# A change to a kernel

A Trainium2 kernel in raw Bass. Each change is traced through the code before it is run; then its result is given, and at the end why.

## The inputs

From the reference program:

~~~python
kernel_name = 'mk_cond_resid_d4_seqx_r2_d2f28e'
~~~

The reference program's inputs, by name, type and shape:

~~~text
x: float32 [8, 512, 512]
itok_B_1_98: int32 [8]
itok_B_0_7: int32 [8]
fside_BxSxS_0: float32 [8, 512, 512]
itok_B_18_1004: int32 [8]
itok_B_0_30: int32 [8]
L0_cond_T: float32 [100, 512, 512]
L1_cond_weight: float32 [8, 512, 512]
L1_cond_bias: float32 [8, 512]
L2_cond_Wq: float32 [512, 512]
L2_cond_bq: float32 [512]
L2_cond_Wk: float32 [512, 512]
L2_cond_bk: float32 [512]
L2_cond_Wv: float32 [512, 512]
L2_cond_bv: float32 [512]
L2_cond_Wo: float32 [512, 512]
L2_cond_bo: float32 [512]
L2_cond_b_prev: float32 [1, 1, 512]
L2_cond_b_self: float32 [1, 1, 512]
L3_cond_W: float32 [32, 512, 512]
L3_cond_b: float32 [32, 512]
~~~

## The kernel

This version passes the check below. Parts that the changes do not touch are left out, as marked.

~~~python
from contextlib import ExitStack
import concourse.bass as bass
from concourse import mybir
F32 = mybir.dt.float32
F32R = mybir.dt.float32r
I32 = mybir.dt.int32
ALU = mybir.AluOpType
ACT = mybir.ActivationFunctionType
AX = mybir.AxisListType
P = 128
B = 8
D = 512
C = D // P
DH = 32
G = 4
HG = P // DH
SCALE = float(DH) ** -0.5
MASKED = -1e30
ROW_MASK = 3 * DH
ROW_MAX = 3 * DH + 1
K_MAX = 3 * DH + 1
K_ALL = 3 * DH + 2
RAW_SETUP = 4
RAW_L0 = 3
RAW_BODY = 6
# ... lines 26 to 32 stand in the diff
    with ExitStack() as ctx:
        def sb(name, shape, dt=F32):
            return ctx.enter_context(nc.sbuf_tensor(name, shape, dt))
        def sem(name):
            return ctx.enter_context(nc.semaphore(name))
        wq_s = sb("wq_s", [P, 2, C, D], F32R)
        wk_s = sb("wk_s", [P, 2, C, D], F32R)
        wv_s = sb("wv_s", [P, 2, C, D], F32R)
        wo_s = sb("wo_s", [P, 2, C, D], F32R)
        kst = sb("kst", [P, 2, HG, D], F32R)
        qst = sb("qst", [P, 2, HG, D], F32R)
        x1h, x1l = kst[:, 0], qst[:, 0]
        ts_s = sb("ts_s", [P, 2, C, D], F32R)
        x2_s = sb("x2_s", [P, 2, C, D], F32R)
        at_s = sb("at_s", [P, 2, C, D], F32R)
        xres = sb("xres", [P, C, D])
        wblk = sb("wblk", [P, 2, 2, D], F32R)
        raw = sb("raw", [P, C, D])
        v_sb = sb("v_sb", [P, C, D])
        probs = sb("probs", [P, 2, 2, D])
        q_f = sb("q_f", [P, D])
        q_hi = sb("q_hi", [P, D], F32R)
# ... lines 55 to 64 stand in the diff
        cst = sb("cst", [P, 2 * P + DH])
        ident, blocks, ones = cst[:, 0:P], cst[:, P:2 * P], cst[:, 2 * P:]
        bcol = sb("bcol", [P, 7, C])
        BQ, BKSELF, BK, BV, BO, B1, B3 = range(7)
        bvec = sb("bvec", [P, 2, C])
        bvs = sb("bvs", [P, 2, C, 2], F32R)
        idx = sb("idx", [1, 3, B], I32)
        len_i = sb("len_i", [B, 1], I32)
        len_f = sb("len_f", [B, 1])
        masks = nc.dram_tensor("masks", (B + 1, D), F32, kind="Internal").ap()
        gb = [ctx.enter_context(nc.psum_tensor(f"gb{n}", [P, D], F32)) for n in range(2)]
        sc = [ctx.enter_context(nc.psum_tensor(f"sc{n}", [P, 2, D], F32)) for n in range(2)]
        pv = ctx.enter_context(nc.psum_tensor("pv", [P, D], F32))
        dn = ctx.enter_context(nc.psum_tensor("dn", [P, D], F32))
        consts_in, mask_made, mask_kept = sem("consts_in"), sem("mask_made"), sem("mask_kept")
        w_hi, w_lo = sem("w_hi"), sem("w_lo")
        bias_mm, bias_ready = sem("bias_mm"), sem("bias_ready")
        raw_in = [sem(f"raw_in{s}") for s in range(C)]
        w1_hi, w1_lo = sem("w1_hi"), sem("w1_lo")
        xb_hi, xb_lo = sem("xb_hi"), sem("xb_lo")
        w3_hi, w3_lo = sem("w3_hi"), sem("w3_lo")
        t_hi, t_lo = sem("t_hi"), sem("t_lo")
        sq_hi, sq_lo = sem("sq_hi"), sem("sq_lo")
        gemm_ready = sem("gemm_ready")
        x1_sum, x1_hi, x1_lo = sem("x1_sum"), sem("x1_hi"), sem("x1_lo")
        x2_part, x2_sum, x2_hi, x2_lo = sem("x2_part"), sem("x2_sum"), sem("x2_hi"), sem("x2_lo")
        x3_sum, x3_hi, x3_lo = sem("x3_sum"), sem("x3_hi"), sem("x3_lo")
        out_ready, out_kept = sem("out_ready"), sem("out_kept")
        b1_in, b3_in = sem("b1_in"), sem("b3_in")
        q_ready, qhi_ready, q_split = sem("q_ready"), sem("qhi_ready"), sem("q_split")
        prod_ready, vself_ready, v_ready = sem("prod_ready"), sem("vself_ready"), sem("v_ready")
        khi_ready, k_split = sem("khi_ready"), sem("k_split")
        qst_in = [sem(f"qst_in{s}") for s in range(2)]
        kst_in = [sem(f"kst_in{s}") for s in range(2)]
        s_ready, red_ready = sem("s_ready"), sem("red_ready")
        mxrep_ready, mt_ready = sem("mxrep_ready"), sem("mt_ready")
        ss_ready, nself_ready = sem("ss_ready"), sem("nself_ready")
# ... lines 102 to 108 stand in the diff
                eng.wait_ge(s, value)
        def units(i):
            return UNITS_L0 + UNITS_BODY * i
        def raws(i):
            return RAW_SETUP + RAW_L0 + RAW_BODY * i
        def raw_shared(w, n):
            return n, w + 1
        def raw_l0(i, n):
            return n % C, (RAW_SETUP if isinstance(i, int) and i == 0 else raws(i - 1) + 2) + n // C + 1
        def raw_w1(i, m):
            return m, raws(i) + 1
        def raw_seq(i, kc):
            return kc, raws(i) + 2
        def raw_w3(i, m, last):
            return m, raws(i) + (3 if last else RAW_BODY)
        def q_filled(i, g):
            return 16 * ((2 * i + g // 2 + 1) * 3 * HG + i + 1)
        def k_filled(i, g):
            return 16 * ((2 * i + g // 2 + 1) * 3 * HG + 2 * (i + 1))
        def cols(m):
            return slice(P * m, P * m + P)
        block = ctx.enter_context(nc.Block())
        @block.sync
        def _(sp):
            def flat(src):
                return src.rearrange("a p n -> (a p) n")
            def load(src, slot_count, used, value):
                slot, _ = slot_count
                wait(sp, used, value)
                sp.dma_start(raw[:, slot], src).then_inc(raw_in[slot], 16)
            for dst, src in ((cst[:, :], consts), (bvec[:, 0, :], b_self), (bvec[:, 1, :], b_prev),
                             (bcol[:, BQ], bq), (bcol[:, BKSELF], bk), (bcol[:, BK], bk),
                             (bcol[:, BV], bv), (bcol[:, BO], bo),
                             (idx[0:1, 0, :], steps), (idx[0:1, 1, :], subjects), (idx[0:1, 2, :], cats),
                             (len_i[:, :], lengths), (xres[0:B, 0, :], iota)):
                sp.dma_start(dst, src).then_inc(consts_in, 16)
            def index(which, i, least, most):
                return sp.value_load(idx[0:1, which, bass.ds(i, 1)], min_val=least, max_val=most)
            def load_t(i, used, value):
                t = index(0, i, 1, 100) - 1
                for n in range(C):
                    load(flat(Tt[bass.ds(t, 1), n]), raw_l0(i, n), used, value + n + 1)
            def load_x(i):
                for n in range(C, 3 * C):
                    m = (n - C) // 2
                    src = flat((x_blk if n % 2 == 0 else xT)[bass.ds(i, 1), m])
                    if n < 2 * C:
                        load(src, raw_l0(i, n), t_lo, C * i + n - C + 1)
                    else:
                        load(src, raw_l0(i, n), (xb_lo, x1_lo)[n % 2], C * i + m - 2 + 1)
            def load_w1(i):
                s = index(1, i, 0, 7)
                wait(sp, x2_part, C * i)
                sp.dma_start(bcol[:, B1], flat(b1[bass.ds(s, 1)])).then_inc(b1_in, 16)
                for m in range(C):
                    if isinstance(i, int) and i == 0:
                        load(flat(w1_blk[bass.ds(s, 1), m]), raw_w1(i, m), (xb_lo, x1_lo)[m % 2], 2 + m // 2 + 1)
# ... lines 166 to 172 stand in the diff
            def fill_row(stack, row, s, source, filled):
                sp.dma_start(stack[row:row + 1, s].bitcast(F32),
                             source.rearrange("a (o n) -> a o n", o=1).to_broadcast([1, HG, D])).then_inc(filled, 16)
# ... lines 176 to 210 stand in the diff
                for m in range(C):
                    used, value = ((sq_lo, C * i + m + 1) if last
                                   else ((xb_lo, x1_lo)[m % 2], C * (i + 1) + 2 + m // 2 + 1))
                    load(flat(w3_blk[bass.ds(c, 1), m]), raw_w3(i, m, last), used, value)
# ... lines 215 to 220 stand in the diff
                for n in range(C):
                    load(src[n], raw_shared(w, n), w_lo, 1 + C * (w - 1) + n + 1 if w else 0)
            sp.wait_ge(consts_in, 13 * 16)
            load_t(0, w_lo, 1 + 3 * C)
            sp.wait_ge(mask_made, 3)
            sp.dma_start(masks[0:B, :], xres[0:B, 1, :]).then_inc(mask_kept, 16)
# ... lines 227 to 232 stand in the diff
                body(i, False)
            body(B - 1, True)
            sp.wait_ge(out_kept, 16 * C * B)
        @block.tensor
        def _(pe):
            def product(dst, lhs, rhs, start, stop):
# ... lines 239 to 248 stand in the diff
                if kc == 0:
                    pe.wait_ge(xb_lo, C * i + m + 1)
                if m == 0:
                    pe.wait_ge(t_lo, C * i + kc + 1)
                chunk(m, kc, lambda h: wblk[:, m % 2, h, cols(kc)], lambda h: ts_s[:, h, kc],
                      before[m] if m < 2 else (x1_sum, C * i + m - 1))
            def l1(i, m, kc):
                if kc == 0:
                    pe.wait_ge(w1_lo, C * i + m + 1)
                if m == 0:
                    pe.wait_ge(x1_lo, C * i + kc + 1)
                first = isinstance(i, int) and i == 0
                chunk(m, kc, lambda h: wblk[:, m % 2, h, cols(kc)], lambda h: (x1h, x1l)[h][:, kc],
                      (x2_part, C * i + m - 1) if m >= 2 else
                      (x1_sum, m + 3) if first else (out_ready, C * (i - 1) + m + 3))
            def projection(i, g, m, kc):
                if g == 0 and m == UNIT_Q:
# ... lines 266 to 301 stand in the diff
                mm.then_inc(s_ready, 1)
            def body(i, last):
                for m in range(C):
                    for kc in range(C):
                        l1(i, m, kc)
                for m in range(C):
                    for kc in range(C):
                        projection(i, 0, m, kc)
                for m in range(C):
                    for kc in range(C):
# ... lines 312 to 318 stand in the diff
                        elif not last:
                            l0(i + 1, n // C, n % C, before_l0)
                    pe.wait_ge(qst_in[slot], q_filled(i, g))
                    pe.wait_ge(kst_in[slot], k_filled(i, g))
                    for t in range(TILES):
# ... lines 324 to 329 stand in the diff
                                   lambda j: kst[0:K_MAX, slot, h0 + j, :])
# ... lines 331 to 337 stand in the diff
                    pe.wait_ge(mxrep_ready, group + 1)
                    for c in range(C):
                        mm = pe.transpose(pv[:, cols(c)], mx_rep[:, cols(c)], ident)
                    mm.then_inc(mt_ready, 1)
                    for n in range(11, 16):
                        beside(n)
                    def prob_scores(t):
                        c, h0 = t // 2, 2 * (t % 2)
                        score_tile(t, lambda j: kst[0:K_ALL, slot, h0 + j, cols(c)],
                                   lambda j: qst[0:K_ALL, slot, h0 + j, :])
                    pe.wait_ge(negm_in, 16 * (group + 1))
                    pe.wait_ge(nself_ready, group + 1)
                    if g == 0:
                        pe.wait_ge(v_ready, C * i + C)
                    for t in range(2):
                        pe.wait_ge(red_ready, TILES * group + TILES - 1 + t)
                        prob_scores(t)
                    for t in range(TILES):
# ... lines 356 to 373 stand in the diff
                    for kc in range(C):
                        mm = product(gb[n][:, 2 * m:2 * m + 2], lambda h: w[:, h, kc, cols(m)],
                                     lambda h: bvs[:, h, kc], kc == 0, kc == C - 1)
                mm.then_inc(bias_mm, 1)
            for m in range(C):
                for kc in range(C):
                    l0(0, m, kc, ((bias_ready, 1), (bias_ready, 3)))
            pe.wait_ge(w_lo, 1 + 4 * C)
            pe.wait_ge(consts_in, 13 * 16)
            body(0, False)
            with pe.Fori(1, B - 1) as i:
                body(i, False)
            body(B - 1, True)
        @block.scalar
        def _(act):
            def hi(dst, slot_count, ready):
# ... lines 390 to 405 stand in the diff
                    hi(wblk[:, m % 2, 0], raw_w1(i, m), w1_hi)
                for kc in range(2):
                    hi(ts_s[:, 0, kc], raw_seq(i, kc), sq_hi)
                for m in range(2, C):
                    act.wait_ge(gemm_ready, units(i) + U_L1 + m - 1)
# ... lines 411 to 437 stand in the diff
                        act.activation(probs[:, t % 2], sc[t % 2][:, :, :], ACT.Exp, scale=SCALE
                                       ).then_inc(probs_ready, 1)
# ... lines 440 to 449 stand in the diff
            for w, dst in enumerate((wq_s, wk_s, wv_s, wo_s)):
                for kc in range(C):
                    hi(dst[:, 0, kc], raw_shared(w, kc), w_hi)
            for kc in range(C):
                hi(ts_s[:, 0, kc], raw_l0(0, kc), t_hi)
            for m in range(C):
                if m >= 2:
                    act.wait_ge(gemm_ready, m - 1)
                hi(wblk[:, m % 2, 0], raw_l0(0, C + 2 * m), xb_hi)
            body(0, False)
            with act.Fori(1, B - 1) as i:
                body(i, False)
            body(B - 1, True)
        @block.gpsimd
        def _(pool):
# ... lines 465 to 470 stand in the diff
                for kc in range(2):
                    lo(ts_s[:, 1, kc], ts_s[:, 0, kc], kc, sq_hi, C * i + kc + 1, sq_lo)
                for m in range(2, C):
# ... lines 474 to 489 stand in the diff
            body(B - 1, True)
        @block.vector
        def _(dve):
            def lo(dst, hi_part, slot, hi_ready, count, ready):
                dve.wait_ge(hi_ready, count)
                dve.tensor_tensor(dst, raw[:, slot], hi_part.bitcast(F32), ALU.subtract).then_inc(ready, 1)
            def split(src, hi_part, lo_part, summed, hi_ready, lo_ready, count):
                dve.wait_ge(summed, count)
                dve.tensor_copy(hi_part, src).then_inc(hi_ready, 1)
                dve.wait_ge(hi_ready, count)
# ... lines 500 to 507 stand in the diff
                dve.wait_ge(gemm_ready, unit + m + 1)
                dve.tensor_tensor(raw[:, slot], gb[m % 2][:, :], raw[:, slot], ALU.add).then_inc(x1_sum, 1)
                split(raw[:, slot], x1h[:, m], x1l[:, m], x1_sum, x1_hi, x1_lo, C * i + m + 1)
            def sum_x2(i, m):
                dve.wait_ge(gemm_ready, units(i) + U_L1 + m + 1)
                dve.scalar_tensor_tensor(out=xres[:, m], in0=gb[m % 2][:, :], scalar=bcol[:, B1, m:m + 1],
                                         in1=x1h[:, m].bitcast(F32), op0=ALU.add, op1=ALU.add).then_inc(x2_part, 1)
# ... lines 515 to 527 stand in the diff
                dve.scalar_tensor_tensor(out=q_f[:, :], in0=gb[UNIT_KSELF % 2][:, :], scalar=bcol[:, BKSELF, g:g + 1],
                                         in1=q_f[:, :], op0=ALU.add, op1=ALU.mult).then_inc(prod_ready, 1)
            def split_k(i, g):
                dve.wait_ge(khi_ready, G * i + g + 1)
# ... lines 532 to 550 stand in the diff
                dve.tensor_scalar(at_s[:, 0, g], num[:, :], bcol[:, BV, g:g + 1], None, ALU.add).then_inc(at_hi, 1)
                dve.wait_ge(at_hi, group + 1)
                dve.scalar_tensor_tensor(out=at_s[:, 1, g], in0=num[:, :], scalar=bcol[:, BV, g:g + 1],
                                         in1=at_s[:, 0, g].bitcast(F32), op0=ALU.add, op1=ALU.subtract
                                         ).then_inc(at_lo, 1)
            def body(i, last):
                dve.wait_ge(b1_in, 16 * (i + 1))
# ... lines 558 to 613 stand in the diff
            dve.wait_ge(consts_in, 13 * 16)
            dve.tensor_copy(len_f[:, :], len_i[:, :]).then_inc(mask_made, 1)
            dve.memset(xres[0:1, 2, :], 1.0).then_inc(mask_made, 1)
            dve.wait_ge(mask_made, 2)
            dve.tensor_scalar(xres[0:B, 1, :], xres[0:B, 0, :], len_f[:, 0:1], MASKED, ALU.is_ge, ALU.mult
                              ).then_inc(mask_made, 1)
            dve.wait_ge(w_hi, 1)
            dve.tensor_tensor(bvs[:, 1], bvec[:, :, :].rearrange("p v c -> p c v"), bvs[:, 0].bitcast(F32),
                              ALU.subtract).then_inc(w_lo, 1)
            for w, dst in enumerate((wq_s, wk_s, wv_s, wo_s)):
                for kc in range(C):
                    lo(dst[:, 1, kc], dst[:, 0, kc], kc, w_hi, 1 + C * w + kc + 1, w_lo)
                if w == 1:
                    for n, which, vec in ((0, BQ, 0), (1, BKSELF, 0), (1, BK, 1)):
                        dve.wait_ge(bias_mm, n + 1)
                        dve.tensor_tensor(bcol[:, which], gb[n][:, 0:2 * C].rearrange("p (c v) -> p v c", v=2)[:, vec],
# ... lines 630 to 643 stand in the diff
                body(i, False)
            body(B - 1, True)
def kernel(**inputs):
    import numpy as np
    import concourse.bacc as bacc
    from concourse.bass_utils import run_bass_kernel_spmd
    def arr(name):
        return np.asarray(inputs[name])
    def stationary(w):
        n = w.shape[0]
        return w.reshape(n, C, P, C, P).transpose(0, 3, 2, 1, 4).reshape(n, C, P, D)
    def transposed(w):
        return w.transpose(0, 2, 1).reshape(w.shape[0], C, P, D)
    def column(b):
        return b.reshape(-1, C, P).transpose(0, 2, 1)
    x, weight = arr("x"), arr("L1_cond_weight")
    consts = np.concatenate([np.eye(P), np.kron(np.eye(HG), np.ones((DH, DH))), np.ones((P, DH))], 1)
    data = {
        "x_blk": stationary(x), "xT": transposed(x), "Tt": transposed(arr("L0_cond_T")),
        "w1_blk": stationary(weight.transpose(0, 2, 1)), "b1": column(arr("L1_cond_bias")),
        "seqT": transposed(arr("fside_BxSxS_0")),
# ... lines 665 to 685 left out
~~~

## The check

Each version is built for the chip and then run in the instruction-level simulator with its race detector on. The run must end, and the outputs must be finite and agree with the reference within bounds. A version can fail by a data race, a semaphore race, a deadlock, NaN or inf, wrong values, a read of memory that it has not written, or a refusal by the build. The simulator fills memory that was never written with NaN and refuses most reads of bytes that still belong to an earlier tile.

## Change 1, to the kernel above

~~~diff
--- before.py
+++ after.py
@@ -26,7 +26,7 @@
 UNITS_L0 = C
 UNITS_BODY = 9 * C
 U_L1, U_PROJ0, U_V, U_PROJ, U_L0 = 0, C, 2 * C, 3 * C, 6 * C
-UNIT_Q, UNIT_KSELF, UNIT_VSELF, UNIT_K = range(4)
+UNIT_Q, UNIT_K, UNIT_KSELF, UNIT_VSELF = range(4)
 TILES = 2 * C
 def build(nc, x_blk, xT, Tt, w1_blk, b1, seqT, wq, wk, wv, wo, bq, bk, bv, bo, b_prev, b_self,
           w3_blk, b3, steps, subjects, lengths, cats, consts, iota, out):
@@ -55,10 +55,10 @@
         q_lo = sb("q_lo", [P, D], F32R)
         k_hi = sb("k_hi", [P, D], F32R)
         k_lo = sb("k_lo", [P, D], F32R)
-        mx_rep = k_lo[:, :].bitcast(F32)
         vself = sb("vself", [P, 2, D])
         nself = sb("nself", [P, D])
         negm = sb("negm", [P, D], F32R)
+        mx_rep = negm[:, :].bitcast(F32)
         num = sb("num", [P, D])
         den = sb("den", [P, D])
         mx = sb("mx", [P, C, HG])
@@ -102,7 +102,8 @@
         negm_ready, negm_in = sem("negm_ready"), sem("negm_in")
         arg_ready, eself_ready, wself_ready = sem("arg_ready"), sem("eself_ready"), sem("wself_ready")
         probs_ready, probs_used = sem("probs_ready"), sem("probs_used")
-        den_ready, fin_read = sem("den_ready"), sem("fin_read")
+        taken = sem("taken")
+        den_ready, num_ready = sem("den_ready"), sem("num_ready")
         recip_ready, norm_ready, at_hi, at_lo = sem("recip_ready"), sem("norm_ready"), sem("at_hi"), sem("at_lo")
         def wait(eng, s, value):
             if not (isinstance(value, int) and value <= 0):
@@ -166,7 +167,7 @@
                     else:
                         load(flat(w1_blk[bass.ds(s, 1), m]), raw_w1(i, m), w3_lo, C * (i - 1) + m + 1)
             def fill(stack, s, parts, filled):
-                for n, part in enumerate(parts):
+                for n, part in parts:
                     for h in range(HG):
                         sp.dma_start(stack[DH * n:DH * n + DH, s, h].bitcast(F32),
                                      part[DH * h:DH * h + DH, :].bitcast(F32)).then_inc(filled, 16)
@@ -176,35 +177,32 @@
             def fill_q(i, g):
                 s = g % 2
                 sp.wait_ge(q_split, G * i + g + 1)
-                fill(qst, s, (q_hi, q_lo, q_hi), qst_in[s])
                 if g < 2:
                     fill_row(qst, ROW_MASK, s, masks[B:B + 1, :], qst_in[s])
+                fill(qst, s, ((0, q_hi), (1, q_lo), (2, q_hi)), qst_in[s])
             def fill_k(i, g):
                 s = g % 2
-                sp.wait_ge(k_split, G * i + g + 1)
-                fill(kst, s, (k_hi, k_hi, k_lo), kst_in[s])
                 if g < 2:
                     fill_row(kst, ROW_MASK, s, masks[bass.ds(i, 1), :], kst_in[s])
                     fill_row(kst, ROW_MAX, s, masks[B:B + 1, :], kst_in[s])
-            def fill_max(i, g):
-                sp.wait_ge(negm_ready, G * i + g + 1)
-                sp.dma_start(qst[ROW_MAX:ROW_MAX + 1, g % 2].bitcast(F32), negm[0:P:DH, :].bitcast(F32)
-                             ).then_inc(negm_in, 16)
+                sp.wait_ge(khi_ready, G * i + g + 1)
+                fill(kst, s, ((0, k_hi), (1, k_hi)), kst_in[s])
+                sp.wait_ge(k_split, G * i + g + 1)
+                fill(kst, s, ((2, k_lo),), kst_in[s])
+            def load_seq(i, kc):
+                load(flat(seqT[bass.ds(i, 1), kc]), raw_seq(i, kc), w1_lo, C * i + kc + 1)
             def body(i, last):
-                for kc in range(C):
-                    load(flat(seqT[bass.ds(i, 1), kc]), raw_seq(i, kc), w1_lo, C * i + kc + 1)
+                for kc in range(2, C):
+                    load_seq(i, kc)
                 fill_q(i, 0)
                 fill_k(i, 0)
                 if not last:
                     load_t(i + 1, sq_lo, C * i)
-                for g in range(G):
-                    if g < G - 1:
-                        fill_q(i, g + 1)
-                    elif not last:
-                        load_x(i + 1)
-                    fill_max(i, g)
-                    if g < G - 1:
-                        fill_k(i, g + 1)
+                for g in range(1, G):
+                    fill_q(i, g)
+                    fill_k(i, g)
+                if not last:
+                    load_x(i + 1)
                 c = index(2, i, 0, 31)
                 wait(sp, out_ready, C * i)
                 sp.dma_start(bcol[:, B3], flat(b3[bass.ds(c, 1)])).then_inc(b3_in, 16)
@@ -215,6 +213,9 @@
                 if not last:
                     load_w1(i + 1)
                 for m in range(C):
+                    if m == C - 1 and not last:
+                        load_seq(i + 1, 0)
+                        load_seq(i + 1, 1)
                     sp.wait_ge(out_ready, C * i + m + 1)
                     sp.dma_start(flat(out[bass.ds(i, 1), m]), xres[:, m]).then_inc(out_kept, 16)
             for w, src in enumerate((wq, wk, wv, wo)):
@@ -227,6 +228,8 @@
             sp.dma_start(masks[B:B + 1, :], xres[0:1, 2, :]).then_inc(mask_kept, 16)
             load_x(0)
             load_w1(0)
+            load_seq(0, 0)
+            load_seq(0, 1)
             sp.wait_ge(mask_kept, 32)
             body(0, False)
             with sp.Fori(1, B - 1) as i:
@@ -239,10 +242,10 @@
                 pe.matmul(dst, lhs(0), rhs(0), start=start, stop=False)
                 pe.matmul(dst, lhs(0), rhs(1), start=False, stop=False)
                 return pe.matmul(dst, lhs(1), rhs(0), start=False, stop=stop)
-            def chunk(m, kc, lhs, rhs, emptied):
+            def chunk(m, kc, lhs, rhs, emptied, bank=None):
                 if kc == 0:
                     wait(pe, *emptied)
-                last = product(gb[m % 2][:, :], lhs, rhs, kc == 0, kc == C - 1)
+                last = product(gb[m % 2][:, :] if bank is None else bank, lhs, rhs, kc == 0, kc == C - 1)
                 if kc == C - 1:
                     last.then_inc(gemm_ready, 1)
             def l0(i, m, kc, before):
@@ -266,36 +269,39 @@
                     pe.wait_ge(sq_lo, C * i + kc + 1)
                 if g == 0 and m == UNIT_K:
                     pe.wait_ge(x2_lo, C * i + kc + 1)
-                w = (wq_s, wk_s, wv_s, wk_s)[m]
+                w = (wq_s, wk_s, wk_s, wv_s)[m]
                 rhs = x2_s if m == UNIT_K else ts_s
                 if m < 2:
                     emptied = ((x2_part, C * i + m + 3) if g == 0 else (v_ready, C * i + m + 3) if g == 1
-                               else ((vself_ready, k_split)[m], G * i + g))
+                               else ((prod_ready, vself_ready)[m], G * i + g))
                 else:
-                    emptied = (q_ready, prod_ready)[m % 2], G * i + g + 1
+                    emptied = (qhi_ready, k_split)[m % 2], G * i + g + 1
                 chunk(m, kc, lambda h: w[:, h, kc, cols(g)], lambda h: rhs[:, h, kc], emptied)
             def values(i, m, kc):
                 chunk(m, kc, lambda h: x2_s[:, h, kc, cols(m)], lambda h: wv_s[:, h, kc],
-                      (v_ready, C * i + m - 1) if m >= 2 else ((vself_ready, k_split)[m], G * i + 1))
+                      (v_ready, C * i + m - 1) if m >= 2 else ((prod_ready, vself_ready)[m], G * i + 1))
             def l2_out(i, last, m, kc):
                 if m == 0:
                     pe.wait_ge(at_lo, G * i + kc + 1)
                 chunk(m, kc, lambda h: wo_s[:, h, kc, cols(m)], lambda h: at_s[:, h, kc],
-                      (x3_sum, C * i + m - 1) if m >= 2 else
-                      ((vself_ready, k_split)[m], G * i + G) if last else (x1_sum, C * (i + 1) + m + 3))
+                      (probs_ready, TILES * G * (i + 1)) if m == 2 else (x3_sum, C * i + 2) if m == 3 else
+                      ((prod_ready, vself_ready)[m], G * i + G) if last else (x1_sum, C * (i + 1) + m + 3),
+                      sc[0][:, 0] if m == 2 else None)
             def l3(i, m, kc):
                 if kc == 0:
                     pe.wait_ge(w3_lo, C * i + m + 1)
                 if m == 0:
                     pe.wait_ge(x3_lo, C * i + kc + 1)
                 chunk(m, kc, lambda h: wblk[:, m % 2, h, cols(kc)], lambda h: x2_s[:, h, kc],
-                      (out_ready, C * i + m - 1) if m >= 2 else (x3_sum, C * i + m + 3))
-            def in_turns(step):
-                for m, kc in [(m, kc) for m in (0, 1) for kc in range(C - 1)] + [(0, C - 1), (1, C - 1)]:
+                      (out_ready, C * i + m - 1) if m >= 2 else (x3_sum, C * i + (1, 4)[m]))
+            def out_order(step):
+                for m, kc in ([(m, kc) for m in range(C - 1) for kc in range(C - 1)]
+                              + [(m, C - 1) for m in range(C - 1)] + [(C - 1, kc) for kc in range(C)]):
                     step(m, kc)
-                for m in range(2, C):
-                    for kc in range(C):
-                        step(m, kc)
+            def l3_order(step):
+                for m, kc in ([(0, 0), (0, 1), (0, 2), (1, 0), (1, 1), (0, 3), (1, 2), (1, 3)]
+                              + [(m, kc) for m in range(2, C) for kc in range(C)]):
+                    step(m, kc)
             def score_tile(t, lhs, rhs):
                 for j in range(2):
                     mm = pe.matmul(sc[t % 2][:, j], lhs(j), rhs(j), start=True, stop=True)
@@ -312,7 +318,7 @@
                         values(i, m, kc)
                 for g in range(G):
                     slot, group = g % 2, G * i + g
-                    before_l0 = ((vself_ready, G * i + G), (k_split, G * i + G))
+                    before_l0 = ((prod_ready, G * i + G), (vself_ready, G * i + G))
                     def beside(n):
                         if g < G - 1:
                             projection(i, g + 1, n // C, n % C)
@@ -324,6 +330,8 @@
                         c, h0 = t // 2, 2 * (t % 2)
                         if t < 2:
                             wait(pe, probs_ready, TILES * group - 1 + t)
+                            if g == 0:
+                                wait(pe, x3_sum, C * i)
                         else:
                             pe.wait_ge(red_ready, TILES * group + t - 1)
                         score_tile(t, lambda j: qst[0:K_MAX, slot, h0 + j, cols(c)],
@@ -331,7 +339,7 @@
                         beside(t)
                         if t == C - 1:
                             pe.wait_ge(prod_ready, group + 1)
-                            wait(pe, fin_read, group)
+                            wait(pe, taken, group)
                             pe.matmul(dn[:, :], blocks, q_f[:, :], start=True, stop=True).then_inc(ss_ready, 1)
                     for n in range(8, 11):
                         beside(n)
@@ -356,18 +364,18 @@
                         c, h0 = t // 2, 2 * (t % 2)
                         pe.wait_ge(probs_ready, TILES * group + t + 1)
                         for j in range(2):
-                            h = h0 + j
-                            rows = slice(DH * h, DH * h + DH)
-                            feats = slice(P * g + DH * h, P * g + DH * h + DH)
-                            pe.matmul(pv[rows, :], v_sb[:, c, feats], probs[:, t % 2, j], start=(c == 0),
-                                      stop=(c == C - 1), tile_position=(0, DH * h))
-                            mm = pe.matmul(dn[rows, :], ones, probs[:, t % 2, j], start=(c == 0),
-                                           stop=(c == C - 1), tile_position=(0, DH * h))
+                            row = DH * (h0 + j)
+                            pe.matmul(pv[row:row + DH, :], v_sb[:, c, P * g + row:P * g + row + DH], probs[:, t % 2, j],
+                                      start=(c == 0), stop=(c == C - 1), tile_position=(0, row))
+                        for j in range(2):
+                            row = (DH * (h0 + j) + P // 2) % P
+                            mm = pe.matmul(dn[row:row + DH, :], ones, probs[:, t % 2, j], start=(c == 0),
+                                           stop=(c == C - 1), tile_position=(0, row))
                         mm.then_inc(probs_used, 1)
                         if t + 2 < TILES:
                             prob_scores(t + 2)
-                in_turns(lambda m, kc: l2_out(i, last, m, kc))
-                in_turns(lambda m, kc: l3(i, m, kc))
+                out_order(lambda m, kc: l2_out(i, last, m, kc))
+                l3_order(lambda m, kc: l3(i, m, kc))
             pe.wait_ge(w_lo, 1 + 2 * C)
             for n, w in enumerate((wq_s, wk_s)):
                 for m in range(C):
@@ -390,16 +398,25 @@
                 slot, count = slot_count
                 act.wait_ge(raw_in[slot], 16 * count)
                 act.activation(dst, raw[:, slot], ACT.Copy).then_inc(ready, 1)
-            def project_q(i, g, first):
-                act.wait_ge(gemm_ready, units(i) + first + UNIT_Q + 1)
-                act.activation(q_f[:, :], gb[UNIT_Q % 2][:, :], ACT.Identity, bias=bcol[:, BQ, g:g + 1]
-                               ).then_inc(q_ready, 1)
-            def project_vk(i, g, first):
+            def evacuate(dst, i, unit, bias, ready):
+                act.wait_ge(gemm_ready, units(i) + unit + 1)
+                act.activation(dst, gb[unit % 2][:, :], ACT.Identity, bias=bias).then_inc(ready, 1)
+            def project_qk(i, g, first):
+                evacuate(q_f[:, :], i, first + UNIT_Q, bcol[:, BQ, g:g + 1], q_ready)
+                evacuate(q_hi[:, :], i, first + UNIT_Q, bcol[:, BQ, g:g + 1], qhi_ready)
+                evacuate(k_hi[:, :], i, first + UNIT_K, bcol[:, BK, g:g + 1], khi_ready)
+            def project_v(i, g, first):
                 act.wait_ge(gemm_ready, units(i) + first + UNIT_VSELF + 1)
+                wait(act, num_ready, G * i + g - 1)
                 act.activation(vself[:, g % 2], gb[UNIT_VSELF % 2][:, :], ACT.Copy).then_inc(vself_ready, 1)
-                act.wait_ge(gemm_ready, units(i) + first + UNIT_K + 1)
-                act.activation(k_hi[:, :], gb[UNIT_K % 2][:, :], ACT.Identity, bias=bcol[:, BK, g:g + 1]
-                               ).then_inc(khi_ready, 1)
+            def take_results(i, g):
+                group = G * i + g
+                act.wait_ge(probs_used, TILES * group + TILES)
+                wait(act, at_lo, group)
+                half = P // 2
+                act.activation(den[0:half, :], dn[half:P, :], ACT.Copy)
+                act.activation(den[half:P, :], dn[0:half, :], ACT.Copy)
+                act.activation(num[:, :], pv[:, :], ACT.Copy).then_inc(taken, 1)
             def body(i, last):
                 for m in range(2):
                     act.wait_ge(gemm_ready, units(i) - 2 + m + 1)
@@ -411,27 +428,29 @@
                     hi(wblk[:, m % 2, 0], raw_w1(i, m), w1_hi)
                 for kc in range(2, C):
                     hi(ts_s[:, 0, kc], raw_seq(i, kc), sq_hi)
-                project_q(i, 0, U_PROJ0)
-                project_vk(i, 0, U_PROJ0)
+                project_qk(i, 0, U_PROJ0)
+                project_v(i, 0, U_PROJ0)
                 for m in range(C):
                     act.wait_ge(gemm_ready, units(i) + U_V + m + 1)
                     act.activation(v_sb[:, m], gb[m % 2][:, :], ACT.Copy).then_inc(v_ready, 1)
                 for g in range(G):
                     group, first = G * i + g, U_PROJ + C * g
+                    if g:
+                        take_results(i, g - 1)
                     act.wait_ge(ss_ready, group + 1)
+                    wait(act, den_ready, group)
                     act.activation(nself[:, :], dn[:, :], ACT.Copy, scale=-1.0).then_inc(nself_ready, 1)
                     if g < G - 1:
-                        project_q(i, g + 1, first)
-                        project_vk(i, g + 1, first)
-                    if g == G - 2 and not last:
-                        for kc in range(C):
-                            hi(ts_s[:, 0, kc], raw_l0(i + 1, kc), t_hi)
-                        for m in range(2):
-                            hi(wblk[:, m % 2, 0], raw_l0(i + 1, C + 2 * m), xb_hi)
-                    if g == G - 1 and not last:
+                        project_qk(i, g + 1, first)
+                    elif not last:
                         for m in range(2, C):
                             act.wait_ge(gemm_ready, units(i) + U_L0 + m - 1)
                             hi(wblk[:, m % 2, 0], raw_l0(i + 1, C + 2 * m), xb_hi)
+                    act.wait_ge(negm_ready, group + 1)
+                    act.dma_start(qst[ROW_MAX:ROW_MAX + 1, g % 2].bitcast(F32), negm[0:P:DH, :].bitcast(F32)
+                                  ).then_inc(negm_in, 16)
+                    if g < G - 1:
+                        project_v(i, g + 1, first)
                     for t in range(TILES):
                         act.wait_ge(s_ready, 2 * TILES * group + TILES + t + 1)
                         wait(act, probs_used, TILES * group + t - 1)
@@ -440,10 +459,22 @@
                         if t == 1:
                             act.wait_ge(arg_ready, group + 1)
                             act.activation(nself[:, :], nself[:, :], ACT.Exp, scale=SCALE).then_inc(eself_ready, 1)
-                for m in range(C):
-                    act.wait_ge(gemm_ready, units(i) + (
-                        (U_L1 + m + 3 if last else U_L0 + m + 3) if m < 2
-                        else U_L0 + (C if last else 2 * C) + m - 1))
+                        if g == G - 2 and not last:
+                            if t < C:
+                                hi(ts_s[:, 0, t], raw_l0(i + 1, t), t_hi)
+                            elif t >= TILES - 2:
+                                m = t - TILES + 2
+                                hi(wblk[:, m % 2, 0], raw_l0(i + 1, C + 2 * m), xb_hi)
+                take_results(i, G - 1)
+                u_out = U_L0 + (0 if last else C)
+                for m in range(2):
+                    act.wait_ge(gemm_ready, units(i) + (U_L1 + m + 3 if last else U_L0 + m + 3))
+                    hi(wblk[:, m % 2, 0], raw_w3(i, m, last), w3_hi)
+                for m in range(C):
+                    act.wait_ge(x3_sum, C * i + m + 1)
+                    act.activation(x2_s[:, 0, m], xres[:, m], ACT.Copy).then_inc(x3_hi, 1)
+                for m in range(2, C):
+                    act.wait_ge(gemm_ready, units(i) + u_out + C + m - 1)
                     hi(wblk[:, m % 2, 0], raw_w3(i, m, last), w3_hi)
             act.wait_ge(consts_in, 13 * 16)
             act.activation(bvs[:, 0], bvec[:, :, :].rearrange("p v c -> p c v"), ACT.Copy).then_inc(w_hi, 1)
@@ -465,6 +496,16 @@
             def lo(dst, hi_part, slot, hi_ready, count, ready):
                 pool.wait_ge(hi_ready, count)
                 pool.tensor_tensor(dst, raw[:, slot], hi_part.bitcast(F32), ALU.subtract).then_inc(ready, 1)
+            def x_lo_block(i, m):
+                lo(wblk[:, m % 2, 1], wblk[:, m % 2, 0], (2 * m) % C, xb_hi, C * i + m + 1, xb_lo)
+            def split_q(i, g):
+                pool.wait_ge(qhi_ready, G * i + g + 1)
+                pool.tensor_tensor(q_lo[:, :], q_f[:, :], q_hi[:, :].bitcast(F32), ALU.subtract).then_inc(q_split, 1)
+            def add_self(i, g):
+                pool.wait_ge(taken, G * i + g + 1)
+                pool.tensor_tensor(den[:, :], den[:, :], nself[:, :], ALU.add).then_inc(den_ready, 1)
+                pool.wait_ge(wself_ready, G * i + g + 1)
+                pool.tensor_tensor(num[:, :], num[:, :], vself[:, g % 2], ALU.add).then_inc(num_ready, 1)
             def body(i, last):
                 for m in range(2):
                     lo(wblk[:, m % 2, 1], wblk[:, m % 2, 0], m, w1_hi, C * i + m + 1, w1_lo)
@@ -474,16 +515,30 @@
                     lo(wblk[:, m % 2, 1], wblk[:, m % 2, 0], m, w1_hi, C * i + m + 1, w1_lo)
                 for kc in range(2, C):
                     lo(ts_s[:, 1, kc], ts_s[:, 0, kc], kc, sq_hi, C * i + kc + 1, sq_lo)
+                split_q(i, 0)
                 for g in range(G):
                     group = G * i + g
+                    if g:
+                        add_self(i, g - 1)
+                    if g < G - 1:
+                        split_q(i, g + 1)
+                    elif not last:
+                        x_lo_block(i + 1, 2)
+                        x_lo_block(i + 1, 3)
                     pool.wait_ge(negm_ready, group + 1)
                     pool.tensor_tensor(nself[:, :], negm[:, :].bitcast(F32), nself[:, :], ALU.subtract
                                        ).then_inc(arg_ready, 1)
                     pool.wait_ge(eself_ready, group + 1)
                     pool.tensor_tensor(vself[:, g % 2], vself[:, g % 2], nself[:, :], ALU.mult
                                        ).then_inc(wself_ready, 1)
+                    if g == G - 2 and not last:
+                        x_lo_block(i + 1, 0)
+                        x_lo_block(i + 1, 1)
+                add_self(i, G - 1)
                 for m in range(C):
                     lo(wblk[:, m % 2, 1], wblk[:, m % 2, 0], m, w3_hi, C * i + m + 1, w3_lo)
+            for m in range(C):
+                x_lo_block(0, m)
             body(0, False)
             with pool.Fori(1, B - 1) as i:
                 body(i, False)
@@ -500,8 +555,6 @@
                 dve.tensor_tensor(lo_part, src, hi_part.bitcast(F32), ALU.subtract).then_inc(lo_ready, 1)
             def t_lo_block(i, kc):
                 lo(ts_s[:, 1, kc], ts_s[:, 0, kc], kc, t_hi, C * i + kc + 1, t_lo)
-            def x_lo_block(i, m):
-                lo(wblk[:, m % 2, 1], wblk[:, m % 2, 0], (2 * m) % C, xb_hi, C * i + m + 1, xb_lo)
             def sum_x1(i, m, unit):
                 slot, count = raw_l0(i, C + 2 * m + 1)
                 dve.wait_ge(raw_in[slot], 16 * count)
@@ -515,13 +568,10 @@
                 dve.wait_ge(x2_part, C * i + m + 1)
                 dve.tensor_tensor(xres[:, m], xres[:, m], x1l[:, m].bitcast(F32), ALU.add).then_inc(x2_sum, 1)
                 split(xres[:, m], x2_s[:, 0, m], x2_s[:, 1, m], x2_sum, x2_hi, x2_lo, C * i + m + 1)
-            def add_to_xres(unit, m, bias, ready):
+            def add_to_xres(unit, m, bias, ready, bank=None):
                 dve.wait_ge(gemm_ready, unit + m + 1)
-                dve.scalar_tensor_tensor(out=xres[:, m], in0=gb[m % 2][:, :], scalar=bcol[:, bias, m:m + 1],
+                dve.scalar_tensor_tensor(out=xres[:, m], in0=gb[m % 2][:, :] if bank is None else bank, scalar=bcol[:, bias, m:m + 1],
                                          in1=xres[:, m], op0=ALU.add, op1=ALU.add).then_inc(ready, 1)
-            def split_q(i, g):
-                group = G * i + g
-                split(q_f[:, :], q_hi[:, :], q_lo[:, :], q_ready, qhi_ready, q_split, group + 1)
             def self_product(i, g, first):
                 dve.wait_ge(gemm_ready, units(i) + first + UNIT_KSELF + 1)
                 dve.wait_ge(q_split, G * i + g + 1)
@@ -532,19 +582,11 @@
                 dve.scalar_tensor_tensor(out=k_lo[:, :], in0=gb[UNIT_K % 2][:, :], scalar=bcol[:, BK, g:g + 1],
                                          in1=k_hi[:, :].bitcast(F32), op0=ALU.add, op1=ALU.subtract
                                          ).then_inc(k_split, 1)
-            def take_results(i, g):
-                group = G * i + g
-                dve.wait_ge(probs_used, TILES * group + TILES)
-                dve.wait_ge(eself_ready, group + 1)
-                wait(dve, at_lo, group)
-                dve.tensor_tensor(den[:, :], dn[:, :], nself[:, :], ALU.add).then_inc(den_ready, 1)
-                dve.wait_ge(wself_ready, group + 1)
-                dve.tensor_tensor(num[:, :], pv[:, :], vself[:, g % 2], ALU.add).then_inc(fin_read, 1)
             def normalise(i, g):
                 group = G * i + g
                 dve.wait_ge(den_ready, group + 1)
                 dve.reciprocal(den[:, :], den[:, :]).then_inc(recip_ready, 1)
-                dve.wait_ge(fin_read, group + 1)
+                dve.wait_ge(num_ready, group + 1)
                 dve.wait_ge(recip_ready, group + 1)
                 dve.tensor_tensor(num[:, :], num[:, :], den[:, :], ALU.mult).then_inc(norm_ready, 1)
                 dve.wait_ge(norm_ready, group + 1)
@@ -558,56 +600,49 @@
                 wait(dve, out_kept, 16 * C * i)
                 for m in range(C):
                     sum_x2(i, m)
-                split_q(i, 0)
+                split_k(i, 0)
                 self_product(i, 0, U_PROJ0)
-                split_k(i, 0)
                 l0_unit = units(i) + U_L0
                 for g in range(G):
                     group, first = G * i + g, U_PROJ + C * g
-                    if g:
-                        take_results(i, g - 1)
                     wait(dve, mxrep_ready, group)
                     for t in range(TILES):
                         c, h0 = t // 2, 2 * (t % 2)
                         dve.wait_ge(s_ready, 2 * TILES * group + t + 1)
                         dve.tensor_reduce(mx[:, c, h0:h0 + 2], sc[t % 2][:, :, :], AX.X, ALU.max).then_inc(red_ready, 1)
-                        if t == C - 1:
-                            if g < G - 1:
-                                split_q(i, g + 1)
-                            elif not last:
-                                sum_x1(i + 1, 0, l0_unit)
-                                x_lo_block(i + 1, 2)
+                        if t == C - 1 and g == G - 1 and not last:
+                            sum_x1(i + 1, 0, l0_unit)
                     dve.wait_ge(red_ready, TILES * (group + 1))
                     dve.tensor_copy(mx_rep.rearrange("p (a d) -> p a d", d=DH),
                                     mx[:, :, :].rearrange("p c (h o) -> p (c h) o", o=1)
                                     .to_broadcast([P, C * HG, DH])).then_inc(mxrep_ready, 1)
                     if g < G - 1:
-                        self_product(i, g + 1, first)
+                        split_k(i, g + 1)
                     elif not last:
                         sum_x1(i + 1, 1, l0_unit)
-                        x_lo_block(i + 1, 3)
                     dve.wait_ge(mt_ready, group + 1)
                     dve.wait_ge(nself_ready, group + 1)
                     dve.scalar_tensor_tensor(out=negm[:, :], in0=pv[:, :], scalar=-1.0, in1=nself[:, :],
                                              op0=ALU.mult, op1=ALU.min).then_inc(negm_ready, 1)
                     if g < G - 1:
-                        split_k(i, g + 1)
+                        self_product(i, g + 1, first)
                     elif not last:
                         sum_x1(i + 1, 2, l0_unit)
                         sum_x1(i + 1, 3, l0_unit)
                     if g == G - 2 and not last:
                         for kc in range(C):
                             t_lo_block(i + 1, kc)
-                        for m in range(2):
-                            x_lo_block(i + 1, m)
                     if g:
                         normalise(i, g - 1)
-                take_results(i, G - 1)
                 normalise(i, G - 1)
                 u_o = units(i) + U_L0 + (0 if last else C)
-                for m in range(C):
-                    add_to_xres(u_o, m, BO, x3_sum)
-                    split(xres[:, m], x2_s[:, 0, m], x2_s[:, 1, m], x3_sum, x3_hi, x3_lo, C * i + m + 1)
+                for m in range(C + 1):
+                    if m < C:
+                        add_to_xres(u_o, m, BO, x3_sum, sc[0][:, 0] if m == 2 else None)
+                    if m:
+                        dve.wait_ge(x3_hi, C * i + m)
+                        dve.tensor_tensor(x2_s[:, 1, m - 1], xres[:, m - 1], x2_s[:, 0, m - 1].bitcast(F32),
+                                          ALU.subtract).then_inc(x3_lo, 1)
                 dve.wait_ge(b3_in, 16 * (i + 1))
                 for m in range(C):
                     add_to_xres(u_o + C, m, B3, out_ready)
@@ -630,14 +665,8 @@
                                           bcol[:, which], ALU.add).then_inc(bias_ready, 1)
             for kc in range(C):
                 t_lo_block(0, kc)
-            for m in range(2):
-                x_lo_block(0, m)
-            sum_x1(0, 0, 0)
-            x_lo_block(0, 2)
-            sum_x1(0, 1, 0)
-            x_lo_block(0, 3)
-            sum_x1(0, 2, 0)
-            sum_x1(0, 3, 0)
+            for m in range(C):
+                sum_x1(0, m, 0)
             dve.wait_ge(mask_kept, 32)
             body(0, False)
             with dve.Fori(1, B - 1) as i:
~~~

### Trace

1. The diff, hunk by hunk.
 - Unit order becomes Q, K, KSELF, VSELF, so Q and KSELF use `gb[0]`, K and VSELF use `gb[1]`.
 - `mx_rep` moves from `k_lo` to `negm`.
 - Semaphores `taken` and `num_ready` replace `fin_read`.
 - `fill` takes numbered parts. `fill_q` puts its row first, `fill_k` writes rows before any wait, and the ROW_MAX DMA moves to ACT.
 - Two `load_seq` calls move to the end of the previous body.
 - `chunk` gains `bank`. The projection waits change, `l2_out` m=2 uses `sc[0][:, 0]`, and `out_order` and `l3_order` replace `in_turns`.
 - First-pass scores wait on `x3_sum`. The `dn` rows are rotated by 64 partitions.
 - ACT takes over `q_hi`, the `pv`/`dn` evacuation and `x3_hi`.
 - Pool takes over `split_q`, `add_self` and `x_lo_block`.
 - DVE loses `split_q`, `take_results` and `x_lo_block`, and runs `split_k` before `self_product`.

2. Projection banks. KSELF (m=2, `gb[0]`) waits `qhi_ready`, which ACT raises after both reads of `gb[0]`. VSELF (m=3, `gb[1]`) waits `k_split`, raised by DVE after `khi_ready`, so both readers of K are finished. The next m=0 and m=1 wait `prod_ready` and `vself_ready`, the last readers of KSELF and VSELF. At g=0 the waits are `x2_part` 4i+3 and 4i+4, and at g=1 `v_ready` 4i+3 and 4i+4, matching the earlier users of each bank.

3. Does `mx_rep` over `negm` collide with the ROW_MAX DMA or with Pool? For group 1, DVE writes `mx_rep` after `s_ready` of all eight first-pass tiles. PE issued those after `pe.wait_ge(negm_in, 16 * (group + 1))` of group 0 and after `probs_ready` 7. ACT raises the third and later `probs_ready` only after `arg_ready`, so Pool has read `negm` too. Within a group, `mt_ready` separates the transposes from the write of `negm`. Ordered.

4. `den`, `num`, `nself`. ACT copies `dn[64:128]` into `den[0:64]`, and the other half likewise, undoing `(DH * (h0 + j) + P // 2) % P`. Head 0 goes to row 64 and returns to row 0. The increment of `taken` sits on the last of three ACT instructions, and the Trainium skill's PSUM page gives ScalarE a strict FIFO queue. `nself` is rewritten after `wait(act, den_ready, group)`. `vself[:, g % 2]` is rewritten after `num_ready` G·i+g−1, the add for group g−2. The next `pv` transposes follow `wait(pe, taken, group)`.

5. Could the engines wait in a circle? For g=1, ACT needs `probs_used` 8, then `ss_ready` 2, then `den_ready` 1. PE raises `ss_ready` 2 after `prod_ready` 2 and `taken` 1. Pool gives `den_ready` 1 from `taken` 1, and only then waits `qhi_ready` 3. No circle appears. The early `load_seq(i + 1, 0)` waits `w1_lo` 4(i+1)+1, which needs the already issued `load_w1(i + 1)` and the first ACT and Pool steps of the next body; neither needs an out DMA.

6. Output layer. m=0, 1, 2 occupy `gb[0]`, `gb[1]`, `sc[0][:, 0]`; m=3 waits `x3_sum` 4i+2 for `gb[1]`. `l3` m=0 waits 4i+1 and m=1 waits 4i+4. `gemm_ready` still rises in the order m=0..3. The next body's scores in `sc[0]` wait `x3_sum` 4(i+1). Sound.

7. `q_f`, `q_hi`, `k_hi` rewrites for g+1 follow `ss_ready` group+1, which PE raises after the `qst_in` and `kst_in` waits of group g. The DMA reads are over by then.

8. The slot-0 stacks have a second tenant: `x1h, x1l = kst[:, 0], qst[:, 0]`. In body i, `sum_x2(i, m)` on DVE reads `x1h[:, m]` (raising `x2_part`), then reads `x1l[:, m]` in `dve.tensor_tensor(xres[:, m], xres[:, m], x1l[:, m].bitcast(F32), ALU.add).then_inc(x2_sum, 1)`. `fill_q(i, 0)` then overwrites `qst[.., 0, h]` for all four h. What orders that write after the m=2 and m=3 reads?

9. Before the change, `split_q(i, 0)` stood on DVE after the loop `for m in range(C): sum_x2(i, m)`, so `q_split` 1 carried all four sums. Now Pool raises it: `pool.wait_ge(qhi_ready, G * i + g + 1)`, with earlier Pool waits on `w1_hi` and `sq_hi` only. `qhi_ready` comes from ACT after `gemm_ready` of Q and the raw loads.

10. Tracing i=0 through PE: Q at g=0 waits `sq_lo` per kc and, at kc=0, `emptied` = (`x2_part`, 3). Count 3 proves that the `x1h[:, 2]` read is done and that sums 0 and 1 finished before it. It says nothing of the `x1l[:, 2]` read, nor of the `x1h[:, 3]` and `x1l[:, 3]` reads. The PE wait that would, `pe.wait_ge(x2_lo, C * i + kc + 1)`, belongs to `m == UNIT_K`, which now follows Q and does not gate it.

11. Does SP supply the missing edge? Before `fill_q(0, 0)`, its body waits only `w1_lo` for `load_seq` kc=2, 3, which Pool raises. `fill_q` itself waits `q_split` alone. So the ROW_MASK DMA and the twelve block DMAs into `qst[:, 0]` are unordered against DVE's reads of `x1l[:, 2]` and `x1l[:, 3]`.

12. The same holds for `kst`. `fill_k(0, 0)` issues its ROW_MASK and ROW_MAX rows before `sp.wait_ge(khi_ready, ...)`, after `q_split` only, and they land in `x1h[96:98, 3]`, which `sum_x2(0, 3)` may still read. The later block fills follow `khi_ready`, hence K and all of `x2_lo`, so only the two rows are exposed. PE's own `l1` reads are covered, because Q's matmuls complete after them in program order.

13. Forecast: the first fault met is in body 0, with DMA writes into `qst[:, 0]` against DVE reads of `x1l[:, 2]` and `x1l[:, 3]`, followed by the `kst` rows. The timing probably lets DVE finish first, so values would likely stay right, but no semaphore chain orders the two. A race detector should report it. No deadlock, bank conflict or illegal operand was found elsewhere.

Verdict before the run: it fails with a data race (chance of passing: 12 in 100).

### Result

The version failed with a data race.

~~~text
RaceCondition: Single-core race (core 0)
WRITE(qst) without proper synchronization with prior op READ(qst) which is DVE instruction #49, but this WRITE is only synchronized with DVE instructions through #48. The current op is SDMA packets on HWDGE queue of SP (qSPDynamicHW) engines 0,1,2,3 (#52 on engine 0).
Prior Instruction I-5223 : DVE TensorTensor wait:S[x2_part]>=3 out=[dt.float32@xres_set+1024:[[2048, 128], [1, 512]]] in=[dt.float32@xres_set+1024:[[2048, 128], [1, 512]], dt.float32@qst_set+1024:[[4096, 128], [1, 512]]] op=AluOpType.add  update:S[x2_sum]++1
Current Instruction I-196 :  SP DMACopy wait:S[q_split]>=1 out=[dt.float32@qst_set+393216:[[4096, 1], [512, 4], [1, 512]]] in=[dt.float32@masks_set+4096:[[512, 1], [0, 4], [1, 512]]] queue=qSPDynamicHW mode=Copy oob_is_err=True cce_op=AluOpType.bypass single_packet=False ant_dge_precooked=False  update:S[qst_in0]+=16
~~~

## Trying a fix

Steps 8 to 12 found this fault: DVE #49 waits `x2_part` 3 and reads `x1l[:, 2]` in `qst`, while SP's ROW_MASK copy waits only `q_split` 1. SP must wait `x2_sum` 4(i+1) before `fill_q(i, 0)`; this also covers both early `kst` rows.

~~~diff
--- before.py
+++ after.py
@@ -195,4 +195,5 @@
                 for kc in range(2, C):
                     load_seq(i, kc)
+                sp.wait_ge(x2_sum, C * i + C)
                 fill_q(i, 0)
                 fill_k(i, 0)
~~~

The fourth `x2_sum` of a body follows every DVE read of `x1h` and `x1l`, since each sum is preceded by its `x2_part`. SP then issues all slot-0 writes later. The sums need only L1 products, `b1_in` and earlier output copies, all requested before this wait, so no circle is expected. The count grows by C per body. The remaining risk is another race that stood behind the first, in the reordered projections or the moved evacuations. Chance of passing: 84 in 100.

The patched version passed the check.

The pass confirms that the `x2_sum` wait closes the reported race and that the check finds no other fault behind it; the patched version was not run on a chip. It is a cure. The wait also holds back the `q` block copies for h = 0 and 1, which touch only columns read earlier, but the ROW_MASK copy is issued before them, spans all four columns and needs the full count. The moves to ACT and Pool stay.

## Why change 1 failed

A write by a DMA or another engine into aliased bytes must be ordered after their last read; the Trainium skill's architecture page says that engines run in parallel and synchronize only through semaphores. Before change 1, `split_q(i, 0)` stood on DVE after all four `sum_x2` calls, so `q_split` carried those reads. A chip could read mask or q data instead of `x1l` if DVE were late.

The trace in hindsight. The forecast was right, by the true cause. Steps 8, 10 and 11 decided it, with step 9 apart from one clause.

Step 9 is false in "earlier Pool waits on `w1_hi` and `sq_hi` only": before body 0, `x_lo_block(0, m)` also waits `xb_hi` 1 to 4. ACT raises those before its body, so the gap stays.

Step 10 holds, but its "now follows Q" describes no change of order: K came after Q before change 1 too.

Step 11's twelve block DMAs all lack the edge, but each writes one h, so only six (h = 2, 3) overlap the two late columns.

Step 12's `kst` rows were a real second gap, which the message did not name. The patched version closes it with the same wait, because `fill_k(i, 0)` follows on the same SP stream. Step 13's timing remark is a guess.

To carry over. When a step that raises a semaphore moves to another engine, list the earlier work its old place in program order implied, and check every consumer of that semaphore that relied on that work, reuse of aliased memory included.
